# A change to a kernel

A Trainium2 kernel in raw Bass for eight cores. Each change is traced through the code before it is run; then its result is given, and at the end why.

## The inputs

The reference program's inputs, by name, type and shape, before any split over the cores:

~~~text
L0_attn_hidden_states: float32 [4, 2048, 4096]
L0_attn_Wq: float32 [4096, 4096]
L0_attn_Wk: float32 [4096, 1024]
L0_attn_Wv: float32 [4096, 1024]
L0_attn_Wo: float32 [4096, 4096]
L0_ffn_gate_qweight: int32 [4096, 1376]
L0_ffn_gate_scales: float32 [32, 11008]
L0_ffn_gate_qzeros: int32 [32, 1376]
L0_ffn_up_qweight: int32 [4096, 1376]
L0_ffn_up_scales: float32 [32, 11008]
L0_ffn_up_qzeros: int32 [32, 1376]
L0_ffn_down_qweight: int32 [11008, 512]
L0_ffn_down_scales: float32 [86, 4096]
L0_ffn_down_qzeros: int32 [86, 512]
~~~

## The kernel

This version passes the check below. Parts that the changes do not touch are left out, as marked.

~~~python
import numpy as np
from contextlib import ExitStack
import concourse.bass as bass
import concourse.mybir as mybir
from concourse.bass_utils import run_bass_kernel_spmd
F32 = mybir.dt.float32
BF16 = mybir.dt.bfloat16
I32 = mybir.dt.int32
I16 = mybir.dt.int16
ALU = mybir.AluOpType
AF = mybir.ActivationFunctionType
AX = mybir.AxisListType
# ... lines 13 to 19 left out
EPS = 1e-5
NEG = -30000.0
SCALE = float(1.0 / np.sqrt(np.float64(D)))
GROUPS = ([("V", 0, False), ("K", 0, False), ("K", 1, False), ("V", 1, False),
# ... lines 24 to 26 left out
TILES = ([(g, t) for t0 in (0, 4) for g in (0, 1) for t in range(t0, t0 + 4)]
         + [(g, t) for g in range(2, len(GROUPS)) for t in range(8)])
NT = len(TILES)
RING = 13
TILES += [(g, t) for g in range(len(GROUPS), len(GROUPS) + 8) for t in range(8)]
K_LIST = [i for i in range(NT) if GROUPS[TILES[i][0]][0] == "K"]
V_LIST = [i for i in range(NT) if GROUPS[TILES[i][0]][0] == "V"]
Q_LIST = [i for i in range(NT) if GROUPS[TILES[i][0]][0] == "Q"]
E_LIST = [i for i in range(NT) if GROUPS[TILES[i][0]][0] != "V"]
KT_LIST = [i for i in K_LIST if GROUPS[TILES[i][0]][2] or TILES[i][1] == 7]
KN = {i: n for n, i in enumerate(K_LIST)}
VN = {i: n for n, i in enumerate(V_LIST)}
QN = {i: n for n, i in enumerate(Q_LIST)}
EN = {i: n for n, i in enumerate(E_LIST)}
KTN = {i: n for n, i in enumerate(KT_LIST)}
BN = {i: n + 1 for n, i in enumerate(i for i in range(NT) if i not in QN)}
NB = len(BN)
ST_SLOT = {i: 15 + n if n < 8 else i + 1 for n, i in enumerate(V_LIST[:16])}
NG = len(GROUPS) + 8
# ... lines 46 to 57 left out
        return (80 + w // 4) * 16 + (w % 4) * 4 + kt - 80
    return (84 + w // 8) * 16 + (w % 8) * 2 + kt - 84
def down_tile_at(f):
    k = -(-(f - 4) * 5 // 12)
    return k if 4 <= f and k < 32 and 4 + k * 12 // 5 == f else None
# ... lines 63 to 68 stand in the diff
    def __init__(self):
        self.n = 0
    def next(self):
        self.n += 1
        return self.n
def build_program():
# ... lines 75 to 78 left out
    def dint(name, shape, dty):
        return nc.dram_tensor(name, shape, dty, kind="Internal").ap()
# ... lines 81 to 90 left out
    c_U = din("c_U", [128, 128], F32)
    c_cmask = din("c_cmask", [128, 128], F32)
    c_maskN = din("c_maskN", [128, 384], F32)
    c_maskF = din("c_maskF", [128, 384], F32)
# ... lines 95 to 101 stand in the diff
    h_sp = dint("h_sp", [2, 128, NF, 512], BF16)
    BASE = 16512
    XT, RG, R2, WW = BASE, BASE + 65536, BASE + 118784, BASE + 184320
    def sb(name, shape, dty, off):
        return nc.alloc_sbuf_tensor_at(name, shape, dty, offset=off)
    xt = [sb("xt0", [128, 32, 512], BF16, XT), sb("xt1", [128, 32, 512], BF16, XT + 32768)]
    oT = [sb("oT0", [128, 8, 4, 512], BF16, XT), sb("oT1", [128, 8, 4, 512], BF16, XT + 32768)]
    x1T = [sb("x1T0", [128, 32, 512], BF16, XT), sb("x1T1", [128, 32, 512], BF16, XT + 32768)]
    hb = [sb("hb0", [128, 35, 512], BF16, RG + 17408), sb("hb1", [128, 16, 512], BF16, RG),
          sb("hb2", [128, 35, 512], BF16, R2)]
    yrow = [sb(f"yrow{i}", [128, 4096], F32, XT + 16384 * i) for i in range(4)]
    P0 = XT + 49152
# ... lines 114 to 120 stand in the diff
    ring = [sb(f"ring{i}", [128, 4, 512], BF16, RG + 4096 * i) for i in range(RING)]
    ly = ([sb(f"ly{i}", [128, 512], F32, R2 + 58368 + 2048 * i) for i in range(3)]
          + [sb(f"ly{i}", [128, 512], F32, WW + 23808 + 2048 * (i - 3)) for i in range(3, 5)]
          + [sb(f"ly{i}", [128, 512], F32, RG + 40960 + 2048 * (i - 5)) for i in range(5, NLY)])
# ... lines 125 to 139 left out
    el_m = sb("el_m", [128, 512], F32, R2 + 58880)
# ... lines 141 to 147 left out
    wd.append(sb("wd3", [128, 4, 8, 128], BF16, WW + 6912))
    wst = sb("wst", [128, 93, 128], BF16, RG + 17408)
    dpk = [sb("dpk0", [128, 93, 16], I32, R2 + 59136), sb("dpk1", [128, 93, 16], I32, RG + 41216)]
    ident = sb("ident", [128, 128], BF16, WW)
    Uc = sb("Uc", [128, 128], F32, WW + 256)
# ... lines 153 to 159 stand in the diff
    cos = sb("cos", [128, 9, 64], F32, WW + 6912)
    sin = sb("sin", [128, 9, 64], F32, WW + 9216)
    sqr = [sb(f"sqr{i}", [128, 512], BF16, WW + 11520 + 1024 * i) for i in range(2)]
    qtr = [sb(f"qtr{i}", [128, 512], BF16, WW + 13568 + 1024 * i) for i in range(2)]
    ek = [sb(f"ek{i}", [128, 512], F32, WW + 15616 + 2048 * i) for i in range(2)]
    ga = [sb(f"ga{i}", [128, 512], F32, WW + 19712 + 2048 * i) for i in range(2)]
    Ts = sb("Ts", [128, 8, 128], F32, WW + 23808)
    xr = [sb(f"xr{i}", [128, 512], F32, WW + 6912 + 2048 * i) for i in range(2)]
    junk = [sb(f"junk{i}", [128, 512], BF16, WW + 11520 + 1024 * i) for i in range(4)]
    junk2 = [sb(f"junk2{i}", [128, 512], BF16, WW + 19712 + 1024 * i) for i in range(4)]
    Y = [sb(f"Y{i}", [128, 512], F32, WW + 15616 + 2048 * i) for i in range(4)]
    ss = [sb(f"ss{i}", [128, 2, 128], F32, WW + 3840 + 1024 * i) for i in range(2)]
    hst = [sb(f"hst{i}", [128, 512], BF16, WW + 6912 + 1024 * i) for i in range(4)]
    SG = [sb(f"SG{i}", [128, 512], F32, WW + 11520 + 2048 * i) for i in range(2)]
    dss = [sb(f"dss{i}", [128, 7, 128], BF16, WW + 19712 + 1792 * i) for i in range(2)]
    X1 = ([sb(f"X1{i}", [128, 512], F32, WW + 15616 + 2048 * i) for i in range(2)]
          + [sb(f"X1{i}", [128, 512], F32, WW + 23808 + 2048 * (i - 2)) for i in range(2, 4)])
    st = sb("st", [128, 2, 8, 8], F32, WW + 27904)
    lnp = [sb(f"lnp{i}", [128, 8, 7], F32, WW + 3072 + 256 * i) for i in range(2)]
    ps = es.enter_context(nc.psum_tensor("ps", [128, 8, 512], F32))
    def bank(i):
        return ps[:, i, :]
# ... lines 182 to 189 stand in the diff
    pe_T, pe_S, pe_PB, pe_VB, pe_O = (sem(n) for n in ("pe_T", "pe_S", "pe_PB", "pe_VB", "pe_O"))
    pe_x1, pe_gu, pe_dn, pe_wd = (sem(n) for n in ("pe_x1", "pe_gu", "pe_dn", "pe_wd"))
    dv_step, dv_bank, dv_nm, dv_ko, dv_sk = (sem(n) for n in ("dv_step", "dv_bank", "dv_nm", "dv_ko", "dv_sk"))
    dv_skT, dv_halo, dv_Tp, dv_T, dv_snm = (sem(n) for n in ("dv_skT", "dv_halo", "dv_Tp", "dv_T", "dv_snm"))
    dv_sq, dv_q, dv_PT, dv_P = (sem(n) for n in ("dv_sq", "dv_q", "dv_PT", "dv_P"))
    dv_eps, dv_st, dv_row, dv_te = sem("dv_eps"), sem("dv_st"), sem("dv_row"), sem("dv_te")
    dv_pk, dv_ws, dv_h = (sem(n) for n in ("dv_pk", "dv_ws", "dv_h"))
    dv_dpk, dv_wd, dv_y2, dv_st2, dv_out = (sem(n) for n in ("dv_dpk", "dv_wd", "dv_y2", "dv_st2", "dv_out"))
    ac_step, ac_e, ac_l, ac_enG, ac_G = (sem(n) for n in ("ac_step", "ac_e", "ac_l", "ac_enG", "ac_G"))
    ac_se, ac_qT, ac_PTp, ac_Sb = (sem(n) for n in ("ac_se", "ac_qT", "ac_PTp", "ac_Sb"))
    ac_O, ac_sq, ac_row, ac_te, ac_sg, ac_x1, ac_sq2, ac_out = (
        sem(n) for n in ("ac_O", "ac_sq", "ac_row", "ac_te", "ac_sg", "ac_x1", "ac_sq2", "ac_out"))
    ac_st, ac_st2 = sem("ac_st"), sem("ac_st2")
    d_c, d_cb = sem("d_c"), sem("d_cb")
    d_xp = [sem(f"d_xp{i}") for i in range(8)]
# ... lines 205 to 211 stand in the diff
    d_yst = [sem(f"d_yst{i}") for i in range(4)]
    d_ly = [sem(f"d_ly{i}") for i in range(NLY)]
    d_pk, d_ss = [sem("d_pk0"), sem("d_pk1")], [sem("d_ss0"), sem("d_ss1")]
    d_hst = [sem(f"d_hst{i}") for i in range(4)]
    d_hb = [sem(f"d_hb{i}") for i in range(len(HP))]
    d_dpk, d_dss = [sem("d_dpk0"), sem("d_dpk1")], [sem("d_dss0"), sem("d_dss1")]
    d_x1 = [sem(f"d_x1{i}") for i in range(4)]
    d_wst, d_wd = sem("d_wst"), [sem(f"d_wd{i}") for i in range(4)]
    d_out0, d_out1 = sem("d_out0"), sem("d_out1")
# ... lines 221 to 223 left out
    def kind(i):
        return GROUPS[TILES[i][0]][0] if 0 <= i < NT else None
    def main(i):
        return GROUPS[TILES[i][0]][2]
    def col(i):
# ... lines 229 to 239 stand in the diff
            if i >= 8:
                t.wait_ge(ac_G, KN[i])
                nq = sum(1 for q in Q_LIST if q < i)
                if nq:
                    t.wait_ge(dv_snm, nq)
            t.matmul(bank(i if i < 8 else 3), Uc[:], ga[i % 2][:], start=True, stop=True).then_inc(pe_G, 1)
        def dense_mm(i, c, b):
            g, tt = TILES[i]
            w_ = ring[(8 * g + c) % RING] if g else first_w[c]
            for j in range(4 * c, 4 * c + 4):
                if i >= NT:
                    x = oT[tt // 4][:, c, tt % 4, (j % 4) * 128:(j % 4 + 1) * 128]
                else:
                    x = (xt if main(i) else xp)[tt // 4][:, j, (tt % 4) * 128:(tt % 4 + 1) * 128]
                mm = t.matmul(bank(b), x, w_[:, j % 4, :], start=(j == 0), stop=(j == 31))
            return mm
        def dense(i):
            g, tt = TILES[i]
# ... lines 258 to 264 stand in the diff
                t.wait_ge(dv_bank, BN[i - 2])
            for c in range(8):
                if tt == 0:
                    n = 8 * g + c
                    t.wait_ge(d_ring[n % RING], 16 * ring_use(n))
                if i == 32:
                    t.wait_ge(d_xp[c], 32)
                elif i == 36:
                    t.wait_ge(d_xm1[c], 32)
                if i in (NT, NT + 4) and c == 0:
                    t.wait_ge(d_oT[tt // 4], 112)
                if NT <= i < NT + 8 and c == 7:
                    t.wait_ge(ac_O, 57 + tt)
                mm = dense_mm(i, c, i % 2)
                if i >= 8 * NG - 4 and c % 2 == 0:
                    row_quarter(4 * (i - 8 * NG + 4) + c // 2)
                if c == 7:
                    mm.then_inc(pe_dense, 1)
                elif tt == 7:
                    mm.then_inc(pe_w, 1)
        def key_transposes(i):
            n = KTN[i]
            src = ko if main(i) else None
# ... lines 288 to 291 left out
            if main(i):
                t.wait_ge(dv_ko, KN[i] + 1)
# ... lines 294 to 296 left out
            for h in range(4):
                mm = t.transpose(TBb[:, 512 + h * 128:512 + (h + 1) * 128],
                                 sqr[i % 2][:, h * 128:(h + 1) * 128], ident[:])
                if src is not None:
                    mm = t.transpose(TBb[:, h * 128:(h + 1) * 128],
                                     src[:, tok(i), h * 128:(h + 1) * 128], ident[:])
            mm.then_inc(pe_KT, 1)
        def state_sum(i):
            n, tt = VN[i], tok(i)
            t.wait_ge(dv_ko, n + 1)
            t.wait_ge(ac_G, 4)
            t.wait_ge(dv_bank, BN[i])
# ... lines 309 to 311 left out
            for h in range(4):
                mm = t.matmul(ps[:, 6, h * 128:(h + 1) * 128], ko_p[:, tt, h * 128:(h + 1) * 128],
                              v_[:, h * 128:(h + 1) * 128], start=True, stop=True)
            mm.then_inc(pe_D, 1)
        def q_transposes(i):
# ... lines 317 to 322 left out
            for h in range(4):
                mm = t.transpose(TBb[:, 512 + h * 128:512 + (h + 1) * 128],
                                 sqr[i % 2][:, h * 128:(h + 1) * 128], ident[:])
            for h in range(4):
                mm = t.transpose(TBb[:, h * 128:(h + 1) * 128],
                                 qtr[i % 2][:, h * 128:(h + 1) * 128], ident[:])
            mm.then_inc(pe_T, 1)
        def scores(i):
            n, tt = QN[i], tok(i)
            if n % 32 == 0:
                t.wait_ge(dv_halo, col(i) // 4 + 1)
                t.wait_ge(ac_G, 16 + 8 * (col(i) // 4 + 1))
# ... lines 335 to 339 left out
            for h in range(4):
                mm = t.matmul(ps[:, 3 + h // 2, (h % 2) * 192:(h % 2 + 1) * 192],
                              sqT[n % 2][:, h * 128:(h + 1) * 128],
                              skT[:, col(i) % 4, tt * 128:tt * 128 + 192], start=True, stop=True)
            mm.then_inc(pe_S, 1)
        def weights_T(i):
            n, tt, kv = QN[i], tok(i), col(i) % 4
            t.matmul(bank(5), koT[:, kv, tt * 128:(tt + 1) * 128], qT[n % 3][:], start=True, stop=True)
            t.wait_ge(dv_P, n + 1)
            for h in range(4):
                mm = t.matmul(ps[:, 5, h * 128:(h + 1) * 128], Pm[n % 2][:, h, 128:256], ident[:],
                              start=False, stop=True, skip_group_check=True)
            mm.then_inc(pe_PB, 1)
            for h in range(4):
                mm = t.matmul(ps[:, 6, h * 64:(h + 1) * 64], Pm[n % 2][:, h, 0:128], ident[:, 0:64],
                              start=True, stop=True)
            if tt < 7:
                if n // 8 * 7 + tt:
                    t.wait_ge(dv_T, n // 8 * 7 + tt)
                mm = t.matmul(ps[:, 4, 384:512], ko[:, tt, kv * 128:(kv + 1) * 128],
                              vv[:, tt, kv * 128:(kv + 1) * 128], start=True, stop=True)
            mm.then_inc(pe_VB, 1)
        def outputs(i):
            n, tt, kv = QN[i], tok(i), col(i) % 4
            t.wait_ge(dv_PT, n + 1)
            t.wait_ge(ac_PTp, n + 1)
            t.matmul(bank(7), vv[:, tt, kv * 128:(kv + 1) * 128], PT[n % 2][:], start=True, stop=True)
            vp = vh[:, col(i) // 4, :] if tt == 0 else vv[:, tt - 1, :]
            t.matmul(bank(7).rearrange("p (h q) -> p h q", h=4)[:, :, 0:64],
                     vp[:, kv * 128:(kv + 1) * 128], PTp[n % 2][:],
                     start=False, stop=True, skip_group_check=True)
            t.matmul(bank(7), Sb[n % 2][:], qT[n % 3][:], start=False, stop=True,
                     skip_group_check=True).then_inc(pe_O, 1)
        def post(i):
# ... lines 374 to 385 left out
            if kind(i - 1) == "K" and i > 12:
                gsum(i - 1)
            if kind(i - 1) == "Q":
                q_transposes(i - 1)
        def row_quarter(n):
# ... lines 391 to 396 left out
            tb = ps[:, 4 + q, :].bitcast(BF16)
            for j in range(8):
                mm = t.transpose(tb[:, j * 128:(j + 1) * 128],
                                 xrow[r % 4][:].rearrange("t a b -> t (a b)")
                                 .rearrange("t (p j) -> t j p", j=32)[:, 8 * q + j, :], ident[:])
            mm.then_inc(pe_x1, 1)
        for c in range(8):
            t.wait_ge(d_xp[c], 16)
            t.wait_ge(d_xm1[c], 16)
            for i in range(8):
                if i == 4:
                    t.wait_ge(d_ring[(8 + c) % RING], 16)
                mm = dense_mm(i, c, i)
                if c == 7:
                    mm.then_inc(pe_dense, 1)
        for c in range(8):
            if c % 2 == 0:
                t.wait_ge(d_xq[c // 2], 16)
            for i in range(8, 12):
                if c == 0:
                    t.wait_ge(dv_bank, BN[i - 8])
# ... lines 418 to 431 stand in the diff
            b = 2 * ((u + 1) % 4)
            t.wait_ge(dv_ws, f + 1)
            if u < 3:
                t.wait_ge(dv_te, (8, 15, 16)[u])
                t.wait_ge(ac_te, (8, 15, 16)[u])
            elif u == 3:
                t.wait_ge(dv_bank, NB + 64)
            for mat in range(2):
# ... lines 440 to 444 left out
                for kt in range(32):
                    if u == 0 and kt % 4 == 2:
                        row_quarter(16 + 8 * mat + kt // 4)
                    mm = t.matmul(bank(b + mat), ws[f % 4][:, mat * 33 + kt, :], x1T[half][:, kt, :],
                                  start=(kt == 0), stop=(kt == 31))
                mm.then_inc(pe_gu, 1)
        def down_mm(G, tt, c, kt):
            return t.matmul(bank(down_bank(G, tt)), hb_at(kt, kt + 1)[:, 0, tt * 128:(tt + 1) * 128],
                            wd[(11 * G + c) % 4][:, :, kt - CH[c][0], :], start=(kt == 0), stop=(kt == NF - 1))
# ... lines 454 to 460 stand in the diff
                    if G % 8 == 0:
                        for n, piece in enumerate(HP):
                            if piece[0] == kt:
                                t.wait_ge(d_hb[n], 16 * (G // 8 + 1))
                    for tt in range(4):
                        if kt == 0 and G < 2:
                            t.wait_ge(dv_h, 169 + 2 * G + tt // 2)
                        elif kt == 0:
                            t.wait_ge(dv_y2, 4 * (G - 2) + tt + 1)
                        mm = down_mm(G, tt, c, kt)
                        if kt == NF - 1:
                            mm.then_inc(pe_dn, 1)
# ... lines 473 to 479 stand in the diff
                for kt in range(*CH[c]):
                    mm = down_mm(15, tt, c, kt)
            mm.then_inc(pe_dn, 1)
    def dve_program(v):
        step = Count()
        def heads(b):
            return bank(b).rearrange("p (h d) -> p h d", h=4)
        def stat_of(what, i):
# ... lines 488 to 493 stand in the diff
            tt = tok(i) if main(i) else 8
            src = heads(bank_of(i))
            cs = cos[:, tt, :].unsqueeze(1).broadcast_to([128, 8, 64])
            sn = sin[:, tt, :].unsqueeze(1).broadcast_to([128, 4, 64])
            dst = Bb[:].rearrange("p (h d) -> p h d", h=4)
            v.wait_ge(d_c, 48)
            v.tensor_tensor(out=Ab[:].rearrange("p (e d) -> p e d", e=8),
                            in0=bank(bank_of(i)).rearrange("p (e d) -> p e d", e=8), in1=cs, op=ALU.mult)
# ... lines 502 to 504 left out
        def rope_sum(i):
            Ab, Bb = (A_m, B_m) if main(i) else (A_p, B_p)
            return v.tensor_tensor(out=sqr[i % 2][:], in0=Ab[:], in1=Bb[:], op=ALU.add)
        def k_front(i):
            if i not in KTN:
                negmax(i).then_inc(dv_nm, 1)
                return
            negmax(i)
            if KTN[i]:
                v.wait_ge(dv_sk, KTN[i])
            rope_products(i).then_inc(dv_nm, 1)
        def k_gate(i):
            if i in KTN:
# ... lines 518 to 520 left out
                v.wait_ge(dv_nm, EN[i] + 1)
                rope_sum(i).then_inc(dv_sk, 1)
            v.wait_ge(ac_l, KN[i] + 1)
            v.scalar_tensor_tensor(out=ga[i % 2][:], in0=bank(bank_of(i)), scalar=0.0, in1=ga[i % 2][:],
                                   op0=ALU.min, op1=ALU.subtract).then_inc(dv_bank, 1)
        def k_norm(i):
            n = KN[i]
            v.wait_ge(ac_e, EN[i] + 1)
# ... lines 529 to 532 left out
            dst = ko if main(i) else ko_p
            if 8 <= n < 16:
                v.wait_ge(pe_D, n - 7)
            for h in range(4):
                s = slice(h * 128, (h + 1) * 128)
                ins = v.scalar_tensor_tensor(out=dst[:, tok(i), s], in0=ek[i % 2][:, s],
                                             scalar=stat[:, 2, i % 2, h:h + 1], in1=ga[i % 2][:, s],
                                             op0=ALU.mult, op1=ALU.mult)
            ins.then_inc(dv_ko, 1)
        def k_evac(i):
# ... lines 543 to 546 left out
            if main(i):
                v.tensor_copy(out=koT[:, :, tok(i) * 128:(tok(i) + 1) * 128], in_=dec)
                v.tensor_copy(out=skT[:, :, 64 + tok(i) * 128:64 + (tok(i) + 1) * 128],
                              in_=rot).then_inc(dv_skT, 1)
            else:
                kc = col(i)
                v.tensor_copy(out=skTh[:, kc * 4:kc * 4 + 4, :], in_=rot[:, :, 64:128]).then_inc(dv_skT, 1)
        def halo(kc):
            v.wait_ge(dv_skT, 2)
            if kc:
                v.wait_ge(pe_S, 32)
            v.tensor_copy(out=skT[:, :, 0:64], in_=skTh[:, kc * 4:kc * 4 + 4, :]).then_inc(dv_halo, 1)
        def v_evac(i):
            n, tt = VN[i], tok(i)
            v.wait_ge(pe_dense, i + 1)
            if main(i):
# ... lines 563 to 565 left out
            elif tt == 7:
# ... lines 567 to 571 left out
            v.tensor_scalar(out=dst, in0=bank(bank_of(i)), scalar1=0.5, scalar2=0.0,
                            op0=ALU.mult, op1=ALU.add).then_inc(dv_bank, 1)
        def pre_state(i):
            n, tt, kc = VN[i], tok(i), VN[i] // 8
            v.wait_ge(pe_D, n + 1)
            if tt == 0:
                v.tensor_copy(out=Ts[:, kc * 4:kc * 4 + 4, :], in_=heads(6)).then_inc(dv_Tp, 1)
                return
            v.wait_ge(d_el[kc], 16 * tt)
# ... lines 581 to 587 stand in the diff
        def s_mask(i):
            n = QN[i]
            mk = maskF if tok(i) == 0 else maskN
            v.wait_ge(pe_S, n + 1)
            if n:
                v.wait_ge(ac_se, n)
            for b in range(2):
                ins = v.scalar_tensor_tensor(
                    out=sws[:, 2 * b:2 * b + 2, :].rearrange("p h c -> p (h c)"),
                    in0=ps[:, 3 + b, 0:384], scalar=SCALE, in1=mk[:], op0=ALU.mult, op1=ALU.add)
            ins.then_inc(dv_step, 1)
# ... lines 599 to 603 left out
        def s_norm(i):
# ... lines 605 to 608 left out
            for h in range(4):
                ins = v.tensor_scalar(out=Pm[n % 2][:, h, 64:256], in0=Pm[n % 2][:, h, 64:256],
                                      scalar1=stat[:, 5, i % 2, h:h + 1], scalar2=0.0,
                                      op0=ALU.mult, op1=ALU.add)
            ins.then_inc(dv_P, 1)
# ... lines 614 to 621 left out
        def q_sum(i):
# ... lines 623 to 625 left out
            v.wait_ge(dv_nm, EN[i] + 1)
            rope_sum(i).then_inc(dv_sq, 1)
        def q_norm(i):
            n = QN[i]
            kv = col(i) % 4
            v.wait_ge(ac_e, EN[i] + 1)
            v.reciprocal(out=stat_of(2, i), in_=stat_of(1, i)).then_inc(dv_step, 1)
            v.wait_ge(dv_step, step.next())
            v.wait_ge(ac_G, 16 + 8 * (col(i) // 4 + 1))
            for h in range(4):
                s = slice(h * 128, (h + 1) * 128)
                ins = v.scalar_tensor_tensor(out=qtr[i % 2][:, s], in0=ek[i % 2][:, s],
                                             scalar=stat[:, 2, i % 2, h:h + 1],
                                             in1=eG[:, tok(i), kv * 128:(kv + 1) * 128],
                                             op0=ALU.mult, op1=ALU.mult)
            ins.then_inc(dv_q, 1)
        def state(i):
            n = QN[i]
            kv = col(i)
            v.wait_ge(pe_VB, n + 1)
            v.wait_ge(ac_Sb, n + 1)
            if tok(i):
                v.wait_ge(dv_T, n // 8 * 7 + tok(i))
            v.wait_ge(d_el[kv // 4], 128)
            v.wait_ge(d_el[2 + kv // 4], 128)
            v.scalar_tensor_tensor(out=Ts[:, kv, :], in0=Ts[:, kv, :], scalar=el_before(i),
                                   in1=ps[:, 4, 384:512], op0=ALU.mult, op1=ALU.add).then_inc(dv_T, 1)
        def q_slot(i):
# ... lines 654 to 671 left out
            if kind(i - 3) == "Q" and tok(i - 3) < 7:
                state(i - 3)
        v_evac(0)
        v_evac(1)
# ... lines 676 to 689 stand in the diff
            v_evac(i)
        k_norm(7)
        for i in range(12, NT):
            if kind(i) == "V":
                v_evac(i)
            if kind(i) == "K":
                k_front(i)
# ... lines 697 to 706 left out
            if i == 34:
                v.wait_ge(d_cb, 64)
                halo(0)
                for b in range(2):
                    ins = v.memset(Pm[b][:, :, 0:64], 0.0)
            if i == 84:
                halo(1)
        def dq(f, p):
            b, z = f % 4, f % 2
            w16 = ws[b][:].bitcast(I16)
            if p < 4:
# ... lines 718 to 725 left out
                ins = v.tensor_scalar(out=w16[:, :, p * 32:(p + 1) * 32],
# ... lines 727 to 729 left out
                if p == 3:
                    ins.then_inc(dv_pk, 1)
            elif p < 6:
# ... lines 733 to 738 left out
            else:
# ... lines 740 to 743 left out
                ins = v.tensor_tensor(out=ws[b][:, j0:j0 + 16, :], in0=w16[:, j0:j0 + 16, :],
                                      in1=ss[z][:, m, :].unsqueeze(1).broadcast_to([128, 16, 128]),
                                      op=ALU.mult)
                if p == 9:
                    ins.then_inc(dv_ws, 1)
        def row_var(p, r, done, sums):
            z = lnp[p]
# ... lines 751 to 758 left out
        def row_pieces(r):
# ... lines 760 to 762 left out
            for g in (0, 2, 4, 5, 6):
                n = 7 * r + g
                v.wait_ge(d_ly[n % NLY], 16 * (n // NLY + 1))
                ins = v.tensor_scalar(out=xrow[r % 4][:, 4 * g:4 * g + 4, :].rearrange("p a b -> p (a b)"),
                                      in0=ly[n % NLY][:], scalar1=lnp[0][:, r, 2:3],
                                      scalar2=lnp[0][:, r, 4:5], op0=ALU.add, op1=ALU.mult)
            ins.then_inc(dv_row, 1)
        def row_evac(r):
            for q in (0, 2):
                v.wait_ge(pe_x1, 4 * r + q + 1)
                v.tensor_copy(out=x1T[r // 4][:, 8 * q:8 * q + 8, r % 4 * 128:(r % 4 + 1) * 128],
                              in_=ps[:, 4 + q, :].bitcast(BF16).rearrange("p (j t) -> p j t", j=8)
                              ).then_inc(dv_te, 1)
        for b in range(2):
            ins = v.memset(lnp[b][:, :, 6:7], EPS)
        ins.then_inc(dv_eps, 1)
        for w in range(64):
# ... lines 780 to 785 stand in the diff
                v.wait_ge(d_yst[w % 4], 16 * (w // 4))
# ... lines 787 to 793 stand in the diff
                v.wait_ge(ac_O, 64)
                v.wait_ge(d_ost[0], 16 * 28)
                v.wait_ge(d_ost[1], 16 * 28)
# ... lines 797 to 804 stand in the diff
            row_evac(r)
        def h_mult(u):
            v.wait_ge(ac_sg, u + 1)
            v.wait_ge(pe_gu, 2 * u + 2)
            if u >= 4:
                v.wait_ge(d_hst[u % 4], 16 * (u // 4))
            v.tensor_tensor(out=hst[u % 4][:], in0=bank(2 * ((u + 1) % 4) + 1), in1=SG[u % 2][:],
                            op=ALU.mult).then_inc(dv_h, 1)
        def dq_down(k):
# ... lines 814 to 821 left out
            for p in range(4):
                ins = v.tensor_scalar(out=w16[:, :, p * 32:(p + 1) * 32], in0=dpk[b][:].bitcast(I16),
                                      scalar1=4 * p, scalar2=15,
                                      op0=ALU.logical_shift_right, op1=ALU.bitwise_and)
            ins.then_inc(dv_dpk, 1)
            v.wait_ge(dv_dpk, k + 1)
            for s, (k0, k1) in enumerate(SEG):
                ins = v.tensor_tensor(out=w16[:, k0:k1, :], in0=w16[:, k0:k1, :],
                                      in1=w16[:, 86 + s, :].unsqueeze(1).broadcast_to([128, k1 - k0, 128]),
                                      op=ALU.subtract)
            ins.then_inc(dv_step, 1)
            v.wait_ge(dv_step, step.next())
            v.wait_ge(d_dss[b], 16 * (k // 2 + 1))
            for s, (k0, k1) in enumerate(SEG):
                ins = v.tensor_tensor(out=wst[:, k0:k1, :], in0=w16[:, k0:k1, :],
                                      in1=dss[b][:, s, :].unsqueeze(1).broadcast_to([128, k1 - k0, 128]),
                                      op=ALU.mult)
            ins.then_inc(dv_wd, 1)
# ... lines 840 to 851 left out
                    dq(f + 2, p)
            if f >= 3 and f + 3 < NF:
                for p in range(10):
                    dq(f + 3, p)
# ... lines 856 to 862 stand in the diff
            G, tt = z // 4, z % 4
            if z == 32:
                v.wait_ge(d_out0, 16 * 16)
            v.wait_ge(ac_x1, z + 1)
            v.wait_ge(pe_dn, z + 1)
            v.tensor_tensor(out=yrow[tt][:, 512 * (G % 8):512 * (G % 8) + 512], in0=bank(down_bank(G, tt)),
                            in1=X1[tt][:], op=ALU.add).then_inc(dv_y2, 1)
            if G == 15:
                row_var(1, 4 + tt, dv_st2, ac_sq2)
                out_rows(4 + tt)
            elif z == 31:
# ... lines 874 to 876 left out
    def act_program(a):
        step = Count()
        def exps(i):
            a.wait_ge(dv_nm, EN[i] + 1)
            for h in range(4):
                s = slice(h * 128, (h + 1) * 128)
                ins = a.activation(out=ek[i % 2][:, s], in_=ps[:, bank_of(i), s], func=AF.Exp,
                                   bias=stat[:, 0, i % 2, h:h + 1], scale=1.0,
# ... lines 885 to 894 stand in the diff
            a.wait_ge(ac_step, step.next())
            a.activation(out=g[:], in_=g[:], func=AF.Ln, bias=1.0).then_inc(ac_l, 1)
        def k_decay(i):
            n = KN[i]
            G = bank(i if i < 8 else 3)
            a.wait_ge(pe_G, n + 1)
# ... lines 901 to 911 stand in the diff
            if n < 56:
                if n >= 2:
                    a.wait_ge(d_ost[n % 2], 16 * (n // 2))
                dst = ost[n % 2][:]
            else:
                if tt >= 4:
                    a.wait_ge(pe_dense, NT)
                dst = oT[tt // 4][:, 7, tt % 4, :]
            a.activation(out=dst, in_=bank(7), func=AF.Copy).then_inc(ac_O, 1)
# ... lines 921 to 929 left out
        def s_exps(i):
# ... lines 931 to 934 left out
            for h in range(4):
                ins = a.activation(out=Pm[n % 2][:, h, 64:256], in_=sws[:, h, :], func=AF.Exp,
                                   bias=stat[:, 3, i % 2, h:h + 1], scale=1.0,
                                   accum_out=stat[:, 4, i % 2, h:h + 1])
            ins.then_inc(ac_se, 1)
        def prev_evac(i):
# ... lines 941 to 944 left out
            a.activation(out=PTp[n % 2][:], in_=ps[:, 6, 0:256].rearrange("p (h q) -> p h q", h=4),
                         func=AF.Copy).then_inc(ac_PTp, 1)
        def state_bf(i):
            n, kv = QN[i], col(i)
            if n >= 2:
                a.wait_ge(pe_O, n - 1)
            a.wait_ge(d_el[kv // 4], 128)
            a.wait_ge(d_el[2 + kv // 4], 128)
            a.wait_ge(dv_Tp, 16)
            if tok(i):
                a.wait_ge(dv_T, n // 8 * 7 + tok(i))
            a.activation(out=Sb[n % 2][:], in_=Ts[:, kv, :], func=AF.Identity,
                         scale=el_before(i)).then_inc(ac_Sb, 1)
# ... lines 958 to 970 left out
        k_front(4)
        k_front(5)
        k_decay(4)
        k_front(6)
        k_decay(5)
        k_front(7)
        k_decay(6)
        k_decay(7)
        for i in range(12, NT):
            if kind(i - 1) == "K" and i > 12:
                k_decay(i - 1)
            if kind(i) == "K":
                k_front(i)
# ... lines 984 to 991 left out
        def row_std(p, r, var, done):
            z = lnp[p]
# ... lines 994 to 997 left out
            a.activation(out=z[:, r, 4:5], in_=z[:, r, 4:5], func=AF.Exp, scale=-0.5).then_inc(ac_step, 1)
# ... lines 999 to 1001 left out
        def row_pieces(r):
# ... lines 1003 to 1005 left out
            for g in (1, 3, 7):
# ... lines 1007 to 1009 left out
                ins = a.activation(out=xrow[r % 4][:, 4 * g:4 * g + 4, :].rearrange("p a b -> p (a b)"),
                                   in_=Y[r % 4][:] if g == 7 else ly[n % NLY][:], func=AF.Identity,
                                   scale=lnp[0][:, r, 4:5], bias=lnp[0][:, r, 5:6])
            ins.then_inc(ac_row, 1)
        def row_evac(r):
            for q in (1, 3):
                a.wait_ge(pe_x1, 4 * r + q + 1)
                a.activation(out=x1T[r // 4][:, 8 * q:8 * q + 8, r % 4 * 128:(r % 4 + 1) * 128],
                             in_=ps[:, 4 + q, :].bitcast(BF16).rearrange("p (j t) -> p j t", j=8),
                             func=AF.Copy).then_inc(ac_te, 1)
# ... lines 1020 to 1029 stand in the diff
                row_std(0, w - 56, dv_st, ac_st)
                row_pieces(w - 56)
        for r in range(4, 8):
            row_evac(r)
        for u in range(len(GU)):
# ... lines 1035 to 1037 left out
            a.activation(out=SG[u % 2][:], in_=bank(2 * ((u + 1) % 4)), func=AF.Silu).then_inc(ac_sg, 1)
        def residual(z):
            G, tt = z // 4, z % 4
            r = 4 * (G // 8) + tt
            a.wait_ge(d_x1[tt], 16 * (G + 1))
            a.activation(out=X1[tt][:], in_=X1[tt][:], func=AF.Identity,
                         scale=lnp[0][:, r, 4:5], bias=lnp[0][:, r, 5:6]).then_inc(ac_x1, 1)
        def out_rows(r):
# ... lines 1046 to 1052 stand in the diff
            residual(tt)
        for z in range(64):
            G, tt = z // 4, z % 4
            a.wait_ge(dv_y2, z + 1)
            sums(yrow[tt][:, 512 * (G % 8):512 * (G % 8) + 512], junk2, z, 4 * (G // 8) + tt, G % 8, ac_sq2)
            if G < 15:
                residual(z + 4)
            if G == 15:
                out_rows(4 + tt)
            elif z == 31:
                for r in range(4):
                    out_rows(r)
    def pool_program(g):
        def w_chunk(n):
            c = n % 8
            if n >= 8 + RING:
                g.wait_ge(pe_w if (n - RING) % 8 < 7 else pe_dense, w_freed(n - RING))
            g.dma_start(out=ring[n % RING][:] if n >= 8 else first_w[c][:],
                        in_=(wqkv[SLAB_OF[n // 8]] if n < NT else wo_t[n // 8 - 16])[:, 4 * c:4 * c + 4, :]
                        ).then_inc(d_ring[n % RING] if n >= 8 else d_xm1[c], 16)
# ... lines 1073 to 1087 left out
        for n in range(16, 8 * NG):
            w_chunk(n)
            if n == 20:
                g.wait_ge(pe_dense, 12)
                for c in range(4):
                    m_chunk(0, c)
            elif n == 25:
                for c in range(4, 8):
# ... lines 1096 to 1107 stand in the diff
            if k < 2:
                g.wait_ge(ac_row, 8)
                g.wait_ge(dv_row, 8)
                for b in range(4):
                    g.wait_ge(d_yst[b], 16 * 16)
# ... lines 1113 to 1117 left out
        for z in range(64):
            G, tt = z // 4, z % 4
            if G:
                g.wait_ge(dv_y2, z - 3)
            g.dma_start(out=X1[tt][:], in_=y_sp[4 * (G // 8) + tt][:, 512 * (G % 8):512 * (G % 8) + 512]
                        ).then_inc(d_x1[tt], 16)
            if z == 35:
                for r in range(4):
                    for j in (0, 2, 1, 3):
                        if j < 2:
# ... lines 1128 to 1135 stand in the diff
                y.wait_ge(dv_bank, NB + w - 1)
            y.dma_start(out=xr[w % 2][:], in_=x_res[w // 8][w % 8]).then_inc(d_xr[w % 2], 16)
        for dst, src in ((Uc, c_U), (cos, c_cos), (sin, c_sin)):
            y.dma_start(out=dst[:], in_=src).then_inc(d_c, 16)
        for i in range(NT + 4):
# ... lines 1141 to 1157 stand in the diff
                    y.wait_ge(ac_O, q + 1)
                    y.dma_start(out=o_sp[q // 8][q % 8 // 4][:, q % 4, :],
                                in_=ost[q % 2][:]).then_inc(d_ost[q % 2], 16)
            if i in (124, 128):
# ... lines 1162 to 1166 left out
                y.wait_ge(pe_dense, i)
                y.wait_ge(d_ost[0], 16 * 28)
                y.wait_ge(d_ost[1], 16 * 28)
                for kv in range(7):
                    y.dma_start(out=oT[half][:, kv, :, :], in_=o_sp[kv][half]).then_inc(d_oT[half], 16)
# ... lines 1172 to 1186 left out
        for w in range(64):
            y.wait_ge(dv_bank, NB + w + 1)
            y.dma_start(out=y_sp[w % 8][:, 512 * (w // 8):512 * (w // 8) + 512],
                        in_=Y[w % 4][:]).then_inc(d_yst[w % 4], 16)
# ... lines 1191 to 1197 left out
            elif w == 52:
# ... lines 1199 to 1201 left out
            elif w == 55:
                y.wait_ge(pe_dense, 8 * NG - 8)
                for n in range(5, NLY):
                    ly_load(n)
            elif w >= 56:
# ... lines 1207 to 1228 left out
        def wd_load(q):
            G, (k0, k1) = q // 11, CH[q % 11]
            if q >= 4:
# ... lines 1232 to 1234 left out
                else:
                    y.wait_ge(pe_wd, p // 11 * 10 + p % 11 + 1)
            y.dma_start(out=wd[q % 4][:, :, 0:k1 - k0, :],
                        in_=wd_sp[4 * (G % 8):4 * (G % 8) + 4, :, k0:k1, :].rearrange("k p t n -> p k t n")
# ... lines 1239 to 1245 left out
        for f in range(2, NF):
# ... lines 1247 to 1261 left out
            elif f == 83:
# ... lines 1263 to 1267 left out
            elif f == 84:
# ... lines 1269 to 1286 left out
                        hb_load(1, n)
        for r in range(4, 8):
            for j in (0, 2, 1, 3):
                if j < 2:
# ... lines 1291 to 1298 stand in the diff
        with nc.Block() as blk:
            blk.tensor(pe_program)
            blk.vector(dve_program)
            blk.scalar(act_program)
# ... lines 1303 to 1365 left out
    for core in range(8):
# ... lines 1367 to 1376 left out
        d.update(x_main=halves(xm), x_pre=halves(xp),
                 x_res=np.ascontiguousarray(xm[:, feat].reshape(8, 128, 8, 512).transpose(2, 0, 1, 3)),
                 c_maskF=shared["c_maskN"] if hf else first,
                 c_cos=table(trig[0]), c_sin=table(trig[1]))
# ... lines 1381 to 1383 left out
    for core in range(8):
# ... lines 1385 to 1387 left out
~~~

## The check

Each version is built for the chip and then run in the instruction-level simulator with its race detector on. The run must end, and the outputs must be finite and agree with the reference within bounds. A version can fail by a data race, a semaphore race, a deadlock, NaN or inf, wrong values, a read of memory that it has not written, or a refusal by the build. The simulator fills memory that was never written with NaN and refuses most reads of bytes that still belong to an earlier tile.

## Change 1, to the kernel above

~~~diff
--- before.py
+++ after.py
@@ -63,6 +63,7 @@
 CH = [(8 * c, min(8 * c + 8, NF)) for c in range(11)]
 HP = [(0, 8), (8, 16), (16, 24), (24, 32), (32, 35), (35, 40), (40, 48), (48, 51), (51, 56), (56, 64),
       (64, 72), (72, 80), (80, 86)]
+OUT_AT = [0, 1280, 2560, 3328, 4096]
 def ring_use(n):
     return n // RING + (1 if n % RING >= 8 else 0)
 class Count:
@@ -95,7 +96,6 @@
     c_cos = din("c_cos", [128, 9, 64], F32)
     c_sin = din("c_sin", [128, 9, 64], F32)
     out = nc.dram_tensor("out", [M, 4096], F32, kind="ExternalOutput").ap()
-    e_sp = dint("e_sp", [2, 2, 8, 512], F32)
     o_sp = dint("o_sp", [7, 2, 128, 4, 512], BF16)
     y_sp = dint("y_sp", [8, 128, 4096], F32)
     wd_sp = dint("wd_sp", [32, 128, NF, 128], BF16)
@@ -114,7 +114,8 @@
     ko_p = sb("ko_p", [128, 8, 512], BF16, P0)
     A_p = sb("A_p", [128, 512], F32, P0 + 10240)
     B_p = sb("B_p", [128, 512], F32, P0 + 12288)
-    el_p = sb("el_p", [128, 512], F32, P0 + 14336)
+    el_p = ([sb(f"el_p{i}", [128, 512], F32, XT + 32768 + 2048 * i) for i in range(4)]
+            + [sb("el_p4", [128, 512], F32, P0 + 14336)])
     vr = ([sb(f"vr{i}", [128, 512], BF16, P0 + 8192 + 1024 * i) for i in range(2)]
           + [sb(f"vr{i}", [128, 512], BF16, XT + 40960 + 1024 * i) for i in range(2, 7)])
     first_w = [sb(f"first_w{i}", [128, 4, 512], BF16, XT + 4096 * i) for i in range(8)]
@@ -153,7 +154,7 @@
     cmask = sb("cmask", [128, 128], BF16, WW + 768)
     maskN = sb("maskN", [128, 384], BF16, WW + 1024)
     maskF = sb("maskF", [128, 384], BF16, WW + 1792)
-    el = sb("el", [128, 2, 2, 4, 8], F32, WW + 3072)
+    el = sb("el", [128, 2, 2, 8, 4], F32, WW + 3072)
     stat = sb("stat", [128, 6, 2, 4], F32, WW + 3584)
     skTh = sb("skTh", [128, 8, 64], BF16, WW + 3840)
     vh = sb("vh", [128, 2, 512], BF16, WW + 4864)
@@ -182,8 +183,12 @@
     TBb = ps[:, 2, :].bitcast(BF16)
     def down_bank(G, tt):
         return (4 * (G % 2) + 2 + tt) % 8
+    def in_block(i):
+        return NT + 8 <= i < 8 * NG - 8
     def bank_of(i):
-        return i if i < 8 else (i - 8 if i < 12 else i % 2)
+        if i < 12:
+            return i % 8
+        return 4 * (i // 4 % 2) + i % 4 if in_block(i) else i % 2
     def sem(name):
         return es.enter_context(nc.semaphore(name))
     pe_dense, pe_w, pe_G, pe_KT, pe_D = (sem(n) for n in ("pe_dense", "pe_w", "pe_G", "pe_KT", "pe_D"))
@@ -205,7 +210,7 @@
     d_xq = [sem(f"d_xq{i}") for i in range(4)]
     d_xm1 = [sem(f"d_xm1{i}") for i in range(8)]
     d_ring = [sem(f"d_ring{i}") for i in range(RING)]
-    d_elst, d_el = sem("d_elst"), [sem(f"d_el{i}") for i in range(4)]
+    d_el = [sem(f"d_el{i}") for i in range(4)]
     d_ost = [sem("d_ost0"), sem("d_ost1")]
     d_oT = [sem("d_oT0"), sem("d_oT1")]
     d_xr = [sem("d_xr0"), sem("d_xr1")]
@@ -229,11 +234,13 @@
         return GROUPS[TILES[i][0]][1]
     def tok(i):
         return TILES[i][1]
+    def el_row(n):
+        return el_m if n >= 16 else el_p[n % 5 if n < 8 else 4]
     def el_before(i):
         kv = col(i)
         if tok(i) == 0:
-            return el[:, 0, kv // 4, kv % 4, 7:8]
-        return el[:, 1, kv // 4, kv % 4, tok(i) - 1:tok(i)]
+            return el[:, 0, kv // 4, 7, kv % 4:kv % 4 + 1]
+        return el[:, 1, kv // 4, tok(i) - 1, kv % 4:kv % 4 + 1]
     def pe_program(t):
         def gsum(i):
             t.wait_ge(dv_bank, BN[i])
@@ -258,7 +265,7 @@
             if i < 14:
                 t.wait_ge(dv_bank, BN[i - 4])
             elif i >= NT + 2:
-                t.wait_ge(dv_bank, NB + i - NT - 1)
+                t.wait_ge(dv_bank, NB + i - NT - (1 if i >= 8 * NG - 6 or i < NT + 8 else 7))
             elif kind(i - 2) == "Q":
                 t.wait_ge(ac_e, EN[i - 2] + 1)
             else:
@@ -418,14 +425,33 @@
                 mm = dense_mm(i, c, i - 8)
                 if c == 7:
                     mm.then_inc(pe_dense, 1)
-            if c % 2 == 1:
+            if c in (2, 3, 5, 7):
                 t.wait_ge(d_c, 48)
-                gsum(4 + c // 2)
+                gsum(4 + (2, 3, 5, 7).index(c))
         for i in range(12, NT):
             dense(i)
             post(i)
+        def wo_block(i0):
+            for i in range(i0, i0 + 4):
+                if i >= NT + 16:
+                    t.wait_ge(dv_bank, NB + i - NT - 7)
+                elif i % 4 < 2 and i < NT + 12:
+                    t.wait_ge(dv_bank, NB + 7 + i % 4)
+            for c in range(8):
+                if i0 % 8 == 0:
+                    n = i0 + c
+                    t.wait_ge(d_ring[n % RING], 16 * ring_use(n))
+                for i in range(i0, i0 + 4):
+                    mm = dense_mm(i, c, bank_of(i))
+                    if c == 7:
+                        mm.then_inc(pe_dense, 1)
+                    elif i % 8 == 7:
+                        mm.then_inc(pe_w, 1)
         for i in range(NT, 8 * NG):
-            dense(i)
+            if not in_block(i):
+                dense(i)
+            elif i % 4 == 0:
+                wo_block(i)
             if i < NT + 4:
                 post(i)
         for u, (f, half) in enumerate(GU):
@@ -454,7 +480,7 @@
         for G in range(16):
             for c, (k0, k1) in enumerate(CH):
                 q = 11 * G + c
-                if G == 15 and c >= 8:
+                if G == 15 and c >= 7:
                     continue
                 t.wait_ge(d_wd[q % 4], 16 * (q // 4 + 1))
                 for kt in range(k0, k1):
@@ -473,7 +499,7 @@
                         elif kt == k1 - 1 and tt == 3:
                             mm.then_inc(pe_wd, 1)
         for tt in range(4):
-            for c in range(8, 11):
+            for c in range(7, 11):
                 q = 11 * 15 + c
                 if tt == 0:
                     t.wait_ge(d_wd[q % 4], 16 * (q // 4 + 1))
@@ -488,6 +514,8 @@
             return stat[:, what, i % 2, :]
         def negmax(i):
             v.wait_ge(pe_dense, i + 1)
+            if 5 < i < 8:
+                v.wait_ge(ac_e, EN[i - 2] + 1)
             return v.tensor_reduce(out=stat_of(0, i), in_=heads(bank_of(i)), axis=AX.X, op=ALU.max, negate=True)
         def rope_products(i):
             Ab, Bb = (A_m, B_m) if main(i) else (A_p, B_p)
@@ -581,7 +609,7 @@
             v.wait_ge(dv_Tp, n)
             for h in range(4):
                 ins = v.scalar_tensor_tensor(out=Ts[:, kc * 4 + h, :], in0=Ts[:, kc * 4 + h, :],
-                                             scalar=el[:, 0, kc, h, tt - 1:tt],
+                                             scalar=el[:, 0, kc, tt - 1, h:h + 1],
                                              in1=ps[:, 6, h * 128:(h + 1) * 128],
                                              op0=ALU.mult, op1=ALU.add)
             ins.then_inc(dv_Tp, 1)
@@ -676,14 +704,14 @@
         v_evac(2)
         k_front(4)
         v_evac(3)
+        k_front(5)
         k_gate(4)
-        k_front(5)
         k_gate(5)
+        k_front(6)
         k_norm(4)
-        k_front(6)
+        k_front(7)
         k_gate(6)
         k_norm(5)
-        k_front(7)
         k_gate(7)
         k_norm(6)
         for i in range(8, 12):
@@ -780,6 +808,8 @@
             i = NT + w
             if w < 4:
                 q_slot(i)
+            if w >= 60:
+                row_evac(w - 60)
             v.wait_ge(pe_dense, i + 1)
             v.wait_ge(d_xr[w % 2], 16 * (w // 2 + 1))
             if w >= 4:
@@ -787,7 +817,7 @@
                 v.wait_ge(ac_sq, w - 3)
             if w >= 60:
                 v.wait_ge(ac_row, w - 59)
-            v.tensor_tensor(out=Y[w % 4][:], in0=bank(i % 2), in1=xr[w % 2][:],
+            v.tensor_tensor(out=Y[w % 4][:], in0=bank(bank_of(i)), in1=xr[w % 2][:],
                             op=ALU.add).then_inc(dv_bank, 1)
             if w == 5:
                 v.wait_ge(pe_O, 64)
@@ -797,8 +827,6 @@
             if 8 <= w < 28:
                 dq((w - 8) // 10, (w - 8) % 10)
             if w >= 56:
-                if w >= 60:
-                    row_evac(w - 60)
                 row_var(0, w - 56, dv_st, ac_sq)
                 row_pieces(w - 56)
         for r in range(4, 8):
@@ -856,7 +884,7 @@
         def out_rows(r):
             v.wait_ge(ac_st2, r + 1)
             for j in range(2):
-                y_ = yrow[r % 4][:, 1024 * j:1024 * j + 1024]
+                y_ = yrow[r % 4][:, OUT_AT[j]:OUT_AT[j + 1]]
                 v.tensor_scalar(out=y_, in0=y_, scalar1=lnp[1][:, r, 2:3], scalar2=lnp[1][:, r, 4:5],
                                 op0=ALU.add, op1=ALU.mult).then_inc(dv_out, 1)
         for z in range(64):
@@ -885,10 +913,10 @@
                                    accum_out=stat[:, 1, i % 2, h:h + 1])
             ins.then_inc(ac_e, 1)
         def k_front(i):
+            if KN[i] >= 2:
+                a.wait_ge(dv_ko, KN[i] - 1)
             exps(i)
             g = ga[i % 2]
-            if KN[i] >= 2:
-                a.wait_ge(dv_ko, KN[i] - 1)
             a.activation(out=g[:], in_=bank(bank_of(i)), func=AF.Abs).then_inc(ac_step, 1)
             a.wait_ge(ac_step, step.next())
             a.activation(out=g[:], in_=g[:], func=AF.Exp, scale=-1.0).then_inc(ac_step, 1)
@@ -901,11 +929,11 @@
             a.activation(out=ga[i % 2][:], in_=G, func=AF.Exp, scale=-1.0).then_inc(ac_enG, 1)
             if main(i):
                 a.activation(out=eG[:, tok(i), :], in_=G, func=AF.Exp)
-            row = el_m if main(i) else el_p
-            if n:
-                a.wait_ge(d_elst, 16 * n)
-            a.activation(out=row[96:128, :], in_=ps[96:128, i if i < 8 else 3, :],
-                         func=AF.Exp).then_inc(ac_G, 1)
+            m = n - 5 if n <= 8 else n - 1
+            if m >= 0 and n != 16:
+                a.wait_ge(d_el[m // 8], 16 * (m % 8 + 1))
+            a.activation(out=el_row(n)[96:128, :].rearrange("p (d h) -> p h d", h=4), in_=ps[96:128, i if i < 8 else 3, :]
+                         .rearrange("p (h d) -> p h d", h=4), func=AF.Exp).then_inc(ac_G, 1)
         def o_evac(i):
             n, tt = QN[i], tok(i)
             a.wait_ge(pe_O, n + 1)
@@ -1020,10 +1048,10 @@
         for w in range(64):
             if w < 4:
                 q_slot(NT + w)
+            if w >= 60:
+                row_evac(w - 60)
             a.wait_ge(dv_bank, NB + w + 1)
             sums(Y[w % 4][:], junk, w, w % 8, w // 8, ac_sq)
-            if w >= 60:
-                row_evac(w - 60)
             if w == 56:
                 a.wait_ge(dv_eps, 1)
             if w >= 56:
@@ -1046,7 +1074,7 @@
             row_std(1, r, dv_st2, ac_st2)
             a.wait_ge(ac_st2, r + 1)
             for j in range(2, 4):
-                y_ = yrow[r % 4][:, 1024 * j:1024 * j + 1024]
+                y_ = yrow[r % 4][:, OUT_AT[j]:OUT_AT[j + 1]]
                 a.activation(out=y_, in_=y_, func=AF.Identity, scale=lnp[1][:, r, 4:5],
                              bias=lnp[1][:, r, 5:6]).then_inc(ac_out, 1)
         for tt in range(4):
@@ -1096,12 +1124,12 @@
                     m_chunk(0, c)
             elif n == 34:
                 g.wait_ge(pe_D, 8)
+                g.wait_ge(d_el[0], 128)
                 for c in range(4):
                     m_chunk(1, c)
             elif n == 44:
                 g.wait_ge(dv_Tp, 16)
-                g.wait_ge(ac_G, 16)
-                g.wait_ge(d_elst, 16 * 16)
+                g.wait_ge(d_el[1], 128)
                 for c in range(4, 8):
                     m_chunk(1, c)
         def scales(k):
@@ -1128,8 +1156,9 @@
                             g.wait_ge(dv_out, 2 * r + j + 1)
                         else:
                             g.wait_ge(ac_out, 2 * r + j - 1)
-                        g.dma_start(out=out[128 * r:128 * r + 128, 1024 * j:1024 * j + 1024],
-                                    in_=yrow[r][:, 1024 * j:1024 * j + 1024]).then_inc(d_out0, 16)
+                        g.wait_ge(pe_wd, 80 + 2 * r + (0, 2, 1, 3).index(j) // 2)
+                        g.dma_start(out=out[128 * r:128 * r + 128, OUT_AT[j]:OUT_AT[j + 1]],
+                                    in_=yrow[r][:, OUT_AT[j]:OUT_AT[j + 1]]).then_inc(d_out0, 16)
     def sp_program(y):
         def xr_load(w):
             if w >= 2:
@@ -1141,17 +1170,12 @@
             if kind(i - 1) == "K":
                 k = i - 1
                 n = KN[k]
-                row = el_m if main(k) else el_p
                 y.wait_ge(ac_G, n + 1)
-                y.dma_start(out=e_sp[n // 16][n // 8 % 2][tok(k):tok(k) + 1, :],
-                            in_=row[127:128, :]).then_inc(d_elst, 16)
-                y.wait_ge(d_elst, 16 * (n + 1))
                 if n % 8:
                     y.wait_ge(d_el[n // 8], 16 * (n % 8))
-                with nc.allow_non_contiguous_dma(reason="a column of decays for each head"):
-                    y.dma_start(out=el[:, n // 16, n // 8 % 2, :, tok(k):tok(k) + 1],
-                                in_=e_sp[n // 16][n // 8 % 2][tok(k):tok(k) + 1, :]
-                                .rearrange("t (h d) -> d h t", h=4)).then_inc(d_el[n // 8], 16)
+                with nc.allow_non_contiguous_dma(reason="a row's decays to the partitions"):
+                    y.dma_start(out=el[:, n // 16, n // 8 % 2, tok(k), :],
+                                in_=el_row(n)[127:128, :]).then_inc(d_el[n // 8], 16)
             if kind(i - 4) == "Q":
                 q = QN[i - 4]
                 if q < 56:
@@ -1291,8 +1315,8 @@
                     y.wait_ge(dv_out, 2 * r + j + 1)
                 else:
                     y.wait_ge(ac_out, 2 * r + j - 1)
-                y.dma_start(out=out[128 * r:128 * r + 128, 1024 * j:1024 * j + 1024],
-                            in_=yrow[r - 4][:, 1024 * j:1024 * j + 1024]).then_inc(d_out1, 16)
+                y.dma_start(out=out[128 * r:128 * r + 128, OUT_AT[j]:OUT_AT[j + 1]],
+                            in_=yrow[r - 4][:, OUT_AT[j]:OUT_AT[j + 1]]).then_inc(d_out1, 16)
         y.wait_ge(d_out0, 16 * 16)
         y.wait_ge(d_out1, 16 * 16)
     with es:
~~~

### Trace

1. The diff, in order.
 - `OUT_AT` cuts the output row at 0, 1280, 2560, 3328, 4096.
 - `e_sp` and `d_elst` go. `el_p` becomes five rows: four at XT+32768 onward and one at P0+14336. `el` is relaid as `[.., 8, 4]`.
 - `in_block`, `bank_of`, `el_row` and `el_before` are new or changed. The `dense` wait changes.
 - The early `gsum` calls move to c = 2, 3, 5, 7. `wo_block` runs tiles 136 to 183 four at a time.
 - The last down group defers c from 7 instead of 8.
 - `negmax` gains an `ac_e` wait. The DVE prologue and `row_evac` are reordered.
 - ACT moves the `dv_ko` wait and rewrites the `k_decay` row write.
 - Pool and SP waits change; one DMA replaces two.

2. Output cuts: DVE takes j = 0, 1 (1280 columns each) and ACT takes j = 2, 3 (768 each). Both out-DMA sites use the same bounds, so all 4096 columns are covered once.

3. Does `wo_block` overwrite a bank still being read? The line `wo_t[n // 8 - 16]` gives NT = 128, and `w_chunk` gives 8*NG = 192. Tiles 136 to 139 take banks 0 to 3, and 140 to 143 take 4 to 7.
 - First trip: tile 136 waits NB+7, so w = 6 (bank 0) is drained; tile 137 waits NB+8, so w = 7 (bank 1) is drained.
 - Banks 2 to 7: DVE passes `v.wait_ge(pe_O, 64)` at w = 5, before NB+7, and PE itself met `ac_O` 57+7 in dense(135).
 - Middle: tile 144 waits NB+9, so w = 8 has left bank 0.
 - Last: dense(184) waits NB+49, and the last tile in bank 0 was 176, w = 48. Tile 186 waits NB+57, covering w = 56. Closed.

4. Do the ring counts survive? In the second block of a group, `i % 8 == 7` is its last tile; c = 0..6 raise `pe_w` and c = 7 raises `pe_dense`, as `dense` did for tt = 7. The first block waits each chunk's `d_ring`. Each c raises once, in chunk order.

5. Can the prologue deadlock? DVE runs k_front(5), k_gate(4), k_gate(5), k_front(6), k_norm(4). k_front(6) needs `ac_e` 1 from exps(4). k_norm(4) needs gsum(4), which needs only k_gate(4). ACT's k_front(6) then waits `dv_ko` 1 before it writes `stat` and `ek`, and k_gate(6) follows. k_gate(7) follows k_norm(5), whose `dv_ko` 2 releases ACT's k_front(7). No cycle.

6. `row_evac(w - 60)` now precedes the wait for tile 188 and later. Its `pe_x1` comes from row quarters inside dense(188), which waits NB+59, already issued. DVE and ACT both reach it after row_pieces(0) at w = 56. No cycle.

7. Pool waits `pe_wd` up to 80+6+1 = 87. Ten increments per G give 80 after G = 7, and G = 8 reaches 87 at c = 6. That G needs `dv_y2` of at most 28 and no X1 load beyond z = 35. DVE at z = 32 waits for these outputs, but PE does not wait for DVE there. Closed. In group 15, chunks 7 to 10 are q = 172 to 175, four distinct `wd` slots; q = 175 reuses p = 171, c = 6, which still raises `pe_wd`.

8. The new decay DMA: ACT writes `(d h)` interleaved, so element 4d+h of row 127 lands at partition d, column h. `el_before` and `pre_state` index time then head, which agrees. Both sides hold 512 fp32 values. No printed rule rejects `[128, 4]` against `[1, 512]`.

9. Space: `el_p0` to `el_p3` span XT+32768 to XT+40960, between `first_w` (ending XT+32768) and `vr2` (XT+40960). Pool's m_chunk(1, 0..3) now waits `d_el[0]` 128, so rows n = 0..7 have been read; m_chunk(1, 4..7) waits `d_el[1]` 128, covering el_p4. Closed.

10. Reuse of the rows. The writer waits `m = n - 5 if n <= 8 else n - 1`, at `d_el[m // 8] >= 16 * (m % 8 + 1)`.
 - n = 0..4: no wait, fresh rows 0..4.
 - n = 5: row 0, m = 0, wait 16, so DMA 0 is done. n = 7: row 2, m = 2, wait 48, so DMA 2 is done.
 - n = 8: `el_row` gives row 4 (`n % 5 if n < 8 else 4`), last used by n = 4. Here m = 3 and the wait is 64, covering DMAs 0 to 3. DMA 4 reads row 4 and needs 80.
 - n = 9: m = 8, `d_el[1]` 16, row 4 read by DMA 8. n = 17: m = 16, `d_el[2]` 16, correct.

11. Does anything else order DMA 4 before ACT's write of n = 8? SP issues DMA 4 only after `d_el[0]` reaches 64, so that value shows it may start, not that it ended. ACT's other wait is `pe_G` 9, from gsum(16), which waits `dv_bank` of tile 16 and `ac_G` 8. `ac_G` 8 is ACT's own n = 7, which waited 48. The Trainium skill's DMA page has the full semaphore increment as the sign that a DMA has landed, so 64 does not stand for the fifth transfer.

12. A possible indirect closer is pre_state of V tile 5, which waits `d_el[0]` 80 on DVE and could reach ACT through gsum(16). Its place in the loop, and that of state_sum on PE, is in left-out lines. The printed chain for n = 8 does not contain it. k_norm requires only `pe_D` n-7, that is state sum 0 for n = 8, so no printed wait forces tile 5's state first.

13. Weighing: banks, ring, prologue and down waits close. The one open access is ACT's write of `el_p4` row 127 for n = 8 against SP's in-flight read for n = 4: the slot and the wait index disagree by one. Unless an unseen order covers it, the race detector should report this pair first.

Verdict before the run: it fails with a data race (chance of passing: 33 in 100).

### Result

The version failed with a data race.

~~~text
RaceCondition: Single-core race (core 0)
WRITE(el_p4_63) without proper synchronization with prior op READ(el_p4_63) that updates d_el0 to 80, but this WRITE only waited on d_el0 >= 64. The prior op is SDMA packets on HWDGE queue of SP (qSPDynamicHW) engines 0,1,2,3,4,5,6,7,8,9,10,11,12,13,14,15 (#7 on engine 0).
Prior Instruction I-37965 :  SP DMACopy out=[dt.float32@el_151_set+16:[[128, 128], [1, 1], [1, 4]]] in=[dt.float32@el_p4_63_set+65024:[[512, 1], [4, 128], [1, 4]]] queue=qSPDynamicHW mode=Copy oob_is_err=True cce_op=AluOpType.bypass single_packet=False ant_dge_precooked=False  update:S[d_el0]+=16
Current Instruction I-33816 : ACT Activation out=[dt.float32@el_p4_63_set+49152:[[512, 32], [1, 4], [4, 128]]] in=[dt.float32@ps_set+394752:[[4096, 32], [1, 512]], 0, 1, 0] func=ActivationFunctionType.Exp  update:S[ac_G]++1
~~~

## Trying a fix

Step 10 found it: I-33816 is ACT's n = 8 write of `el_p4`, I-37965 the n = 4 read raising `d_el0` to 80; m must be 4. The relaid `el` also likely puts tile 126's decay at word 119, where the `lnp[1]` EPS memset precedes `state(126)`; move it.

~~~diff
--- before.py
+++ after.py
@@ -802,7 +802,4 @@
                               in_=ps[:, 4 + q, :].bitcast(BF16).rearrange("p (j t) -> p j t", j=8)
                               ).then_inc(dv_te, 1)
-        for b in range(2):
-            ins = v.memset(lnp[b][:, :, 6:7], EPS)
-        ins.then_inc(dv_eps, 1)
         for w in range(64):
             i = NT + w
@@ -822,4 +819,7 @@
             if w == 5:
                 v.wait_ge(pe_O, 64)
+                for b in range(2):
+                    ins = v.memset(lnp[b][:, :, 6:7], EPS)
+                ins.then_inc(dv_eps, 1)
                 v.wait_ge(ac_O, 64)
                 v.wait_ge(d_ost[0], 16 * 28)
@@ -930,5 +930,5 @@
             if main(i):
                 a.activation(out=eG[:, tok(i), :], in_=G, func=AF.Exp)
-            m = n - 5 if n <= 8 else n - 1
+            m = 4 if n == 8 else n - 5 if n < 8 else n - 1
             if m >= 0 and n != 16:
                 a.wait_ge(d_el[m // 8], 16 * (m % 8 + 1))
~~~

The n = 8 write now waits `d_el[0]` 80, which SP reaches without ACT's n = 8, so no cycle. Word 64+32+5*4+3 = 119 equals 64+7*7+6 of `lnp[1]`; at w = 5 `state(126)` has run and has waited for ACT's `Sb` read, and ACT needs `dv_eps` only at w = 56. Remaining risk: a left-out early user of `dv_eps`, or another fault hidden behind the first race. Chance of passing: 80 in 100.

The patched version passed the check.

The run confirms that waiting for `d_el[0]` 80 removes the reported race; it was not run on a chip. This cures the fault and gives up nothing but the early memset. The value "m must be 4" is too strict: 4 to 7 would all cover the fifth transfer. The memset hunk was not tested alone, and its tile 126 rests on the left-out lines of `GROUPS`.

## Why change 1 failed

A transfer's full completion count, or an event ordered after that count, shows that its read of a row has ended; a count that lets it start does not. The Trainium skill's DMA page gives that rule. Before the change `a.wait_ge(d_elst, 16 * n)` covered every earlier row read. A chip has the same unordered pair and could send n = 8's decays as n = 4's.

A further fault, not reported and not run alone, has its own rule: bytes shared by two buffers may be rewritten only after the last read of the old one. In the old layout word 119 was a time 7 of the main half, which `el_before` never reads. In the new one the early memset would replace a decay that tok 6 still reads, with no race to report where `dv_T` orders the ACT read after it.

The trace in hindsight. Step 10 decided it. The message settles the doubt of steps 11 and 12: no unseen order covered the pair; step 12 rested on left-out lines.

Step 5, "which needs only k_gate(4)", is false: PE reaches gsum(4) behind `d_c` 48, `d_xq` and `dv_bank` 1 to 4. The DVE evacuations involved precede `k_front(5)`, so no cycle follows.

Step 13, "The one open access", is false: if the last Q group is column 7, as the first try takes it, the EPS memset of `lnp` was open too. Step 8 compared indices and counts only, and step 9's space check left `lnp` out. Step 9's "`vr2` (XT+40960)" is also false: `XT + 40960 + 1024 * i` with i from 2 starts `vr2` at XT+43008, so the gap after `el_p3` is only wider and no overlap follows. The trace named no second fault.

To carry over. When a row rotation is introduced with its own wait index, check at the trip where the rotation ends that the awaited transfer is the last reader of that slot, or one issued only after that reader's full count. When a buffer is relaid, map again every write of a buffer that shares its bytes.
